# Macaron block: top-2 mixture-of-experts halves around causal-free single-head attention

A Trainium2 kernel in raw Bass, and a series of changes to it. Each change is traced through the code, then its result is given.

The kernel adds half of a top-2 expert layer to x, then attention, then a second half expert layer, with B = 4, E = 8, eight token tiles and NS = 23 expert tiles. Each engine runs its own program, and every order between engines is a semaphore count. Round f normalises x, chooses experts, ranks the pairs and builds `list_ps` with one-hot matmuls, from which come the gather index `tok` and the scatter index `place`. The pool engine gathers rows into a ring of `XG` = 4, the tensor engine multiplies split high and low parts of rows and weights, the vector and scalar engines add the bias and apply the relu, and the pool engine scatters into `z_dram[f]`. The sync queue loads inputs, expert weights, attention weights and the scattered rows, which are then added to `x`.

## The inputs

The reference program's inputs, by name, type and shape:

~~~text
L0_attn_x: float32 [4, 256, 512]
L0_attn_Wqkv: float32 [512, 384]
L0_attn_bqkv: float32 [384]
L0_attn_Wo: float32 [128, 512]
L0_attn_bo: float32 [512]
L0_ffn_W_gate: float32 [512, 8]
L0_ffn_b_gate: float32 [8]
L0_ffn_W_e: float32 [8, 512, 512]
L0_ffn_b_e: float32 [8, 512]
~~~

## The kernel

This version passes the check below. Parts that the changes do not touch are left out, as marked.

~~~python
from contextlib import ExitStack
import concourse.bass as bass
from concourse import mybir
P = 128
ALU = mybir.AluOpType
ACT = mybir.ActivationFunctionType
F32 = mybir.dt.float32
F32R = mybir.dt.float32r
BF16 = mybir.dt.bfloat16
I32 = mybir.dt.int32
U32 = mybir.dt.uint32
AX_X = mybir.AxisListType.X
EPS = 1e-5
TOP_K = 2
def macaron_kernel(nc, x_in, w_qkv, b_qkv, w_o, b_o, w_gate, b_gate, w_e, b_e, out):
    B, S, H = x_in.shape
    E, _, HO = w_e.shape
    D = w_o.shape[0]
    T = B * S
    NT = T // P
    NC = H // P
    TB = S // P
    J = NT * TOP_K
    JB = TB * TOP_K
    NS = T * TOP_K // P + E - 1
    WE = NC * H
    SCALE = float(D) ** -0.5
    HALF_MEAN = 0.5 / TOP_K
    NO_PAIR = 2 * TOP_K * T
    assert S == 2 * P and D == P and HO == H and H == 512 and NT <= 8 and NT % 2 == 0
    assert T & (T - 1) == 0
    x_rows = x_in.rearrange("b s h -> (b s) h")
    out_rows = out.rearrange("b s h -> (b s) h")
    with ExitStack() as ctx:
        def sb(name, shape, dt=F32, at=ctx):
            return at.enter_context(nc.sbuf_tensor(name, shape, dt))
        def psum(name, shape):
            return ctx.enter_context(nc.psum_tensor(name, shape, F32))
        def sem(name):
            return ctx.enter_context(nc.semaphore(name))
        xn_dram = [nc.dram_tensor(f"xn_dram{f}", [T, H], F32, kind="Internal") for f in range(2)]
        z_dram = [nc.dram_tensor(f"z_dram{f}", [TOP_K * T, H], F32, kind="Internal") for f in range(2)]
        XN = 4
        XG = 4
        YB = 4
        ZB = 2
        ZT = 6
        MR = 8
# ... lines 49 to 57 left out
        bg = sb("bg", [E, 1])
        bo_bc = sb("bo_bc", [P, H])
        bv_bc = sb("bv_bc", [P, D])
        bqk = sb("bqk", [P, 2])
        stats = sb("stats", [P, MR, 6])
        mv = sb("mv", [P, MR, 2])
# ... lines 64 to 127 left out
        ZR = [z_att, z_end]
# ... lines 129 to 141 left out
        CONSTS = 11
        ATT_LOADS = 5
# ... lines 144 to 185 left out
        z_summed = sem("z_summed")
        x_ffn = sem("x_ffn")
        bo_added = sem("bo_added")
        qk_done = sem("qk_done")
# ... lines 190 to 202 left out
        def of(kind, b):
            return [(kind, i) for i in range(TB * b, TB * (b + 1))]
        uses = [u for b in range(B) for u in of("g0", b)] + [("exp0", t) for t in range(NS)]
        uses += of("att", 0)
        norms = [u for b in range(B) for u in of("g0", b)] + of("att", 0) + of("att", 1)
        for b in range(B):
            uses += (of("att", b + 1) if b + 1 < B else []) + (of("g1", b - 1) if b else [])
            norms += (of("g1", b - 1) if b else []) + (of("att", b + 2) if b + 2 < B else [])
        norms += of("g1", B - 1)
        uses += of("g1", B - 1) + [("exp1", t) for t in range(NS)]
        use_no = {u: n for n, u in enumerate(uses)}
        norm_no = {u: n for n, u in enumerate(norms)}
        def xn_slot(n):
            return n if n < NT else n % XN
        def xn_at(n):
            s = xn_slot(n)
            return xn[:, s, :] if s < XN else xn_more[:, s - XN, :]
        def last_in_slot(n):
            return next((m for m in range(n - 1, -1, -1) if xn_slot(m) == xn_slot(n)), None)
        def stores_from(s, upto):
            return sum(1 for n in range(upto) if xn_slot(n) == s and norms[n][0] != "att")
        MARK_AT = 12
        WARM_SPLIT = 6
        WARM_ATT = 14
        WARM = [14, 12]
        AHEAD = 5
        DVE_HALVES = [1, 3, 5, 11, 12, 13, 14, 15]
        POOL_HALVES = [n for n in range(2 * E) if n not in DVE_HALVES]
        BE_ACT = [E - 2, E - 1]
        def half(w, n):
            return w[:, n * (WE // 2):(n + 1) * (WE // 2)]
        def split_lo(eng, n, done):
            eng.wait_ge(hi_made, n + 1)
            eng.tensor_tensor(half(wlo, n), half(raw, n), half(whi, n).bitcast(F32),
                              ALU.subtract).then_inc(done, 1)
        HEAD, STEP = 2, 4
        LOOPS = (NS - 1 - HEAD) // STEP
        REST = HEAD + LOOPS * STEP
        def slot_uses(ring, s):
            return sum(1 for t in range(NS) if t % ring == s)
        block = ctx.enter_context(nc.Block())
        @block.sync
        def _(sp):
            for b in range(B):
                sp.dma_start(x[:, TB * b:TB * (b + 1), :],
                             x_rows[b * S:(b + 1) * S, :].rearrange("(t p) h -> p t h", p=P)
                             ).then_inc(x_in_sem[b], 16)
            for n in range(2 * E):
                if n >= AHEAD:
                    sp.wait_ge(hi_made, n - AHEAD + 1)
                rows = w_e[n // 2].rearrange("(c p) h -> p c h", p=P)
                sp.dma_start(half(raw, n).rearrange("p (c h) -> p c h", h=H),
                             rows[:, NC // 2 * (n % 2):NC // 2 * (n % 2 + 1), :]
                             ).then_inc(raw_in[n], 16)
            sp.wait_ge(gathered[XG - 1], 16)
            sp.dma_start(wqkv[:], w_qkv.rearrange("(c p) n -> p c n", p=P)).then_inc(att_in, 16)
            sp.dma_start(wo[:], w_o).then_inc(att_in, 16)
            sp.dma_start(bqk[:], b_qkv[0:2 * D].rearrange("(j d) -> d j", j=2),
                         allow_slow_non_contiguous=True).then_inc(att_in, 16)
            sp.dma_start(bv_bc[:], b_qkv[2 * D:3 * D].partition_broadcast(P)).then_inc(att_in, 16)
            sp.dma_start(bo_bc[:], b_o.partition_broadcast(P)).then_inc(att_in, 16)
            def load_z(f, i):
                ring = (ZB, ZT)[f]
                if i == 0:
                    for s in range(YB):
                        sp.wait_ge(scattered[s], 16 * (f + 1) * slot_uses(YB, s))
                if i >= ring:
                    sp.wait_ge(x_ffn, f * NT + i - ring + 1)
                if f == 0 and i < TB:
                    for k in range(TOP_K):
                        sp.dma_start(ZR[f][:, i % ring, k, :],
                                     z_dram[f].rearrange("(k t p) h -> k t p h", k=TOP_K, p=P)[k, i]
                                     ).then_inc(z_first[i][k], 16)
                    return
                sp.dma_start(ZR[f][:, i % ring, :, :],
                             z_dram[f].rearrange("(k t p) h -> t p k h", k=TOP_K, p=P)[i]
                             ).then_inc(z_in[f][i % ring], 16)
            for i in range(NT):
                load_z(0, i)
            for i in range(min(ZT, NT)):
                load_z(1, i)
            for i in range(NT):
                sp.wait_ge(x_ffn, NT + i + 1)
                sp.dma_start(out_rows[i * P:(i + 1) * P, :], x[:, i, :]).then_inc(out_stored, 16)
                if i + ZT < NT:
                    load_z(1, i + ZT)
            sp.wait_ge(out_stored, 16 * NT)
        @block.gpsimd
        def _(pool):
            steps = [0]
            def link(ins):
                steps[0] += 1
                ins.then_inc(const_step, 1)
                pool.wait_ge(const_step, steps[0])
            pool.memset(ones_row[:], 1.0).then_inc(const_made, 1)
            link(pool.memset(ident[:], 0.0))
            pool.affine_select(out=ident[:], in_=ident[:], compare_op=ALU.not_equal, fill=1.0, base=0,
                               pattern=[[-1, P]], channel_multiplier=1).then_inc(const_made, 1)
            pool.memset(neg_half[:], -0.5).then_inc(const_made, 1)
            pool.iota(iota_e[:], pattern=[[1, E]], base=0, channel_multiplier=0,
                      allow_small_or_imprecise_dtypes=True).then_inc(const_made, 1)
            link(pool.memset(ones[:], 1.0))
            pool.affine_select(out=before[:], in_=ones[:], compare_op=ALU.is_gt, fill=0.0, base=0,
                               pattern=[[1, P]], channel_multiplier=-1).then_inc(const_made, 1)
            pool.iota(iota_r[:], pattern=[[1, P]], base=0, channel_multiplier=0,
                      allow_small_or_imprecise_dtypes=True).then_inc(const_made, 1)
            pool.iota(iota_t[:], pattern=[[1, NS]], base=0, channel_multiplier=0,
                      allow_small_or_imprecise_dtypes=True).then_inc(const_made, 1)
            pool.iota(thresh[:], pattern=[[0, E], [P, NT]], base=0, channel_multiplier=0,
                      allow_small_or_imprecise_dtypes=True).then_inc(const_made, 1)
            pool.iota(part_id[:], pattern=[[0, 1]], base=0, channel_multiplier=1,
                      allow_small_or_imprecise_dtypes=True).then_inc(const_made, 1)
            pool.iota(place_id[:].rearrange("p (t k) -> p t k", k=TOP_K), pattern=[[P, NT], [T, TOP_K]],
                      base=-NO_PAIR, channel_multiplier=0,
                      allow_small_or_imprecise_dtypes=True).then_inc(const_made, 1)
            pool.memset(zeros_e[:], 0.0).then_inc(const_made, 1)
            def deviations(kind, b):
# ... lines 320 to 326 left out
            def gather(f, t):
                if t >= XG:
                    pool.wait_ge(tp_full, use_no[(f"exp{f}", t - XG)] + 1)
                pool.indirect_dma_start(
                    out=xg[:, t % XG, :], out_offset=None, in_=xn_dram[f][:, :],
                    in_offset=bass.IndirectOffsetOnAxis(ap=tok[:, t:t + 1], axis=0)
                ).then_inc(gathered[t % XG], 16)
            def scatter(f, t):
                pool.wait_ge(yrow_made, f * NS + t + 1)
# ... lines 336 to 339 left out
            def experts(f):
                pool.wait_ge(tok_made, f + 1)
                for s in range(NT):
                    pool.wait_ge(xn_stored[s], 16 * stores_from(s, len(norms) if f else NT))
                for t in range(XG):
                    gather(f, t)
                for t in range(NS):
                    if t + XG < NS:
                        gather(f, t + XG)
                    scatter(f, t)
            def sum_z(i):
                pool.wait_ge(z_in[0][i % ZB], 16 * (i // ZB))
                z = ZR[0][:, i % ZB, :, :]
                pool.tensor_tensor(z[:, 0, :], z[:, 0, :], z[:, 1, :], ALU.add).then_inc(z_summed, 1)
            def add_bo(b):
                for i in range(TB * b, TB * (b + 1)):
                    pool.wait_ge(xn_made, norm_no[("att", i)] + 1)
                    pool.tensor_tensor(x[:, i, :], x[:, i, :], bo_bc[:], ALU.add).then_inc(bo_added, 1)
            def attention_input(b):
                for i in range(TB * b, TB * (b + 1)):
# ... lines 360 to 365 left out
            experts(0)
            pool.wait_ge(att_in, 16 * ATT_LOADS)
            deviations("att", 0)
            attention_input(1)
# ... lines 370 to 383 left out
        def _(act):
            act.dma_start(be_bc[0:1, :], b_e.rearrange("(a e) h -> a (e h)", a=1)).then_inc(be_in, 16)
            act.dma_start(wg[:], w_gate.rearrange("(c p) e -> p c e", p=P)).then_inc(gate_in, 16)
            act.dma_start(bg[:], b_gate.rearrange("(e a) -> e a", a=1),
                          allow_slow_non_contiguous=True).then_inc(gate_in, 16)
            def split_hi(n):
                act.wait_ge(raw_in[n], 16)
                act.activation(half(whi, n), half(raw, n), ACT.Copy).then_inc(hi_made, 1)
# ... lines 392 to 396 left out
            def copy_gate(f, b):
                for i in range(TB * b, TB * (b + 1)):
                    n = use_no[(f"g{f}", i)]
                    store_xn(f, i)
                    if f * B + b:
                        act.wait_ge(gate_done, f * B + b)
                    act.wait_ge(tp_full, n + 1)
                    act.activation(xt_gate[:, :, (i % TB) * P:(i % TB + 1) * P],
                                   tp_ps[n % 2][:].rearrange("p (c t) -> p c t", c=NC),
                                   ACT.Copy).then_inc(tp_copied, 1)
            def copy_logits(f, b):
                m = f * B + b
                act.wait_ge(gate_done, m + 1)
                if m:
                    act.wait_ge(logit_done, m)
                act.activation(logit_t[:], gate_ps, ACT.Identity, bias=bg[:]).then_inc(gate_copied, 1)
            def copy_att(b):
                for i in range(TB * b, TB * (b + 1)):
                    n = use_no[("att", i)]
                    if b:
                        act.wait_ge(v_done, b)
                    act.wait_ge(tp_full, n + 1)
                    act.activation(xt_att[:, :, (i % TB) * P:(i % TB + 1) * P],
                                   tp_ps[n % 2][:].rearrange("p (c t) -> p c t", c=NC),
                                   ACT.Copy).then_inc(tp_copied, 1)
            def mark_partition(f):
                act.wait_ge(in_tile_made, f + 1)
                act.activation(mark[:, 0, :, :], in_tile[:], ACT.Identity, scale=part_id[:]
                               ).then_inc(mark_made, 1)
            def experts(f):
                n0 = use_no[(f"exp{f}", 0)]
                def hi_rows(t, full, done):
                    act.wait_ge(tp_full, full)
                    if done is not None:
                        act.wait_ge(exp_done, done)
                    act.activation(xt_hi[:, t % 2, :], tp_ps[(n0 + t) % 2][:], ACT.Copy
                                   ).then_inc(tp_copied, 1)
                def relu(t, made, sent):
                    act.wait_ge(ypre_made, made)
                    if sent is not None:
                        act.wait_ge(scattered[t % YB], sent)
                    act.activation(yrow[:, t % YB, :], ypre[:, t % 2, :], ACT.Relu,
                                   scale=HALF_MEAN).then_inc(yrow_made, 1)
                def sent(t):
                    return 16 * (f * slot_uses(YB, t % YB) + t // YB)
                def tile(t):
                    if t + 1 < NS:
                        hi_rows(t + 1, n0 + t + 2, f * NS + t or None)
                    relu(t, f * NS + t + 1, sent(t) or None)
                hi_rows(0, n0 + 1, None)
                for t in range(HEAD + STEP):
                    tile(t)
                with act.Fori(1, LOOPS) as r:
                    for j in range(STEP):
                        t = HEAD + j
                        hi_rows(t + 1, r * STEP + (n0 + t + 2), r * STEP + (f * NS + t))
                        relu(t, r * STEP + (f * NS + t + 1), r * (16 * STEP // YB) + sent(t))
                for t in range(REST, NS):
                    tile(t)
            def copy_qk(b):
# ... lines 457 to 459 left out
                for j in range(2):
                    act.activation(qk[:, j, :], qk_ps[:, j * S:(j + 1) * S], ACT.Identity,
                                   bias=bqk[:, j:j + 1]).then_inc(qk_copied, 1)
            def softmax(b):
                act.wait_ge(nmax_made, b + 1)
# ... lines 465 to 473 left out
                if b:
                    copy_logits(0, b - 1)
                copy_gate(0, b)
                for n in range(2 * b + 1 if b else 0, 2 * b + 3):
                    split_hi(n)
            copy_logits(0, B - 1)
            for n in range(2 * B + 1, MARK_AT):
                split_hi(n)
            mark_partition(0)
            for n in range(MARK_AT, 2 * E):
                split_hi(n)
            for e in BE_ACT:
                act.wait_ge(be_done, e + 1)
                act.activation(be_bc[:, e * H:(e + 1) * H], be_ps[e % len(be_ps)][:], ACT.Copy
                               ).then_inc(be_copied_act, 1)
            experts(0)
            act.wait_ge(att_in, 16 * ATT_LOADS)
            copy_att(0)
            copy_qk(0)
            for b in range(B):
                if b + 1 < B:
                    copy_att(b + 1)
                softmax(b)
                if b >= 2:
                    copy_logits(1, b - 2)
                if b + 1 < B:
                    copy_qk(b + 1)
                act.wait_ge(pt_done, b + 1)
                if b:
                    act.wait_ge(ot_done, b)
                act.activation(pt[:].rearrange("p t s -> p (t s)"), sp_ps[:], ACT.Copy
                               ).then_inc(pt_copied, 1)
                act.wait_ge(ot_done, b + 1)
                act.activation(ot, sp_ps[:, 0:S], ACT.Copy).then_inc(ot_copied, 1)
                if b:
                    copy_gate(1, b - 1)
            copy_logits(1, B - 2)
            copy_gate(1, B - 1)
            copy_logits(1, B - 1)
            mark_partition(1)
            experts(1)
        @block.tensor
        def _(pe):
            def warm_up(n, bank=rk_ps):
                for _ in range(n):
                    pe.matmul(bank[:], ones[:], ones[:].unsqueeze(1).broadcast_to([P, 4, P]),
                              start=True, stop=True)
            def broadcast_be(e):
                if e >= len(be_ps):
                    pe.wait_ge(be_copied, e - len(be_ps) + 1)
                pe.matmul(be_ps[e % len(be_ps)][:], ones_row[:], be_bc[0:1, e * H:(e + 1) * H],
                          start=True, stop=True).then_inc(be_done, 1)
            def transpose_xn(kind, b):
                for i in range(TB * b, TB * (b + 1)):
                    n, m = use_no[(kind, i)], norm_no[(kind, i)]
                    pe.wait_ge(xn_made, m + 1)
                    if n >= 2:
                        if n - 2 in exp_uses:
                            pe.wait_ge(xt_made, exp_uses[n - 2] + 1)
                        else:
                            pe.wait_ge(tp_copied, n - 1)
                    for c in range(NC):
                        last = pe.transpose(tp_ps[n % 2][:, c * P:(c + 1) * P],
                                            xn_at(m)[:, c * P:(c + 1) * P], ident[:])
                    last.then_inc(tp_full, 1)
# ... lines 539 to 552 left out
            def count(f, b):
                pe.wait_ge(onehot_made, f * B + b + 1)
                if b:
                    pe.wait_ge(rank_read, f * (B + 1) + b)
                elif f:
                    pe.wait_ge(rank_read, B + 1)
                for i in range(TB * b, TB * (b + 1)):
                    for k in range(TOP_K):
                        pe.matmul(rank[:, i, :], before[:], onehot[:, i, k, :],
                                  start=(i == 0 and k == 0), stop=False, skip_group_check=True)
                        rest = onehot[:, i, k, :].unsqueeze(1).broadcast_to([P, NT - i, E])
                        last = pe.matmul(rank[:, i + 1:NT + 1, :], ones[:], rest,
                                         start=False, stop=(i == NT - 1 and k == TOP_K - 1),
                                         skip_group_check=True)
                last.then_inc(rank_done, 1)
            def token_list(f):
                pe.wait_ge(mark_made, 2 * (f + 1))
                for j in range(J):
                    if j % JB == 0:
                        pe.wait_ge(row_hot_made, (f * J + j) // JB + 1)
                    last = pe.matmul(list_ps, row_hot[:, j, :], mark[:, :, j, :],
                                     start=(j == 0), stop=(j == J - 1))
                last.then_inc(list_done, 1)
                warm_up(WARM[f])
            def experts(f):
                n0 = use_no[(f"exp{f}", 0)]
                def transposes(t, landed, free_sem, free):
                    pe.wait_ge(gathered[t % XG], landed)
                    pe.wait_ge(free_sem, free)
                    for c in range(NC):
                        last = pe.transpose(tp_ps[(n0 + t) % 2][:, c * P:(c + 1) * P],
                                            xg[:, t % XG, c * P:(c + 1) * P], ident[:])
                    last.then_inc(tp_full, 1)
                def product(t, tile_no, made, read):
                    e = pe.value_load(eid[0:1, bass.ds(tile_no, 1)], min_val=0, max_val=E - 1)
                    pe.wait_ge(xt_made, made)
                    if read is not None:
                        pe.wait_ge(ypre_made, read)
                    n = 0
                    for rows, w in ((xt_hi, whi), (xt_hi, wlo), (xt_lo, whi)):
                        for c in range(NC):
                            last = pe.matmul(y_ps[t % 2][:], rows[:, t % 2, c * P:(c + 1) * P],
                                             w[:, bass.ds(e * WE + c * H, H)],
                                             start=(n == 0), stop=(n == 3 * NC - 1))
                            n += 1
                    last.then_inc(exp_done, 1)
                def landed(t):
                    return 16 * (f * slot_uses(XG, t % XG) + t // XG + 1)
                def tile(t):
                    if t + 1 < NS:
                        if t:
                            transposes(t + 1, landed(t + 1), xt_made, f * NS + t)
                        else:
                            transposes(t + 1, landed(t + 1), tp_copied, n0)
                    product(t, t, f * NS + t + 1, f * NS + t - 1 if f or t >= 2 else None)
                transposes(0, landed(0), tp_copied, n0 - 1)
                pe.wait_ge(eid_made, f + 1)
                if f == 0:
                    warm_up(WARM_SPLIT)
                    pe.wait_ge(lo_made_dve, len(DVE_HALVES))
                    pe.wait_ge(lo_made_pool, len(POOL_HALVES))
                    pe.wait_ge(be_copied, E - len(BE_ACT))
                    pe.wait_ge(be_copied_act, len(BE_ACT))
                for t in range(HEAD):
                    tile(t)
                with pe.Fori(0, LOOPS) as r:
                    for j in range(STEP):
                        t = HEAD + j
                        transposes(t + 1, r * (16 * STEP // XG) + landed(t + 1), xt_made,
                                   r * STEP + (f * NS + t))
                        product(t, r * STEP + t, r * STEP + (f * NS + t + 1), r * STEP + (f * NS + t - 1))
                for t in range(REST, NS):
                    tile(t)
            def project_qk(b):
                pe.wait_ge(tp_copied, use_no[("att", TB * (b + 1) - 1)] + 1)
                if b:
                    pe.wait_ge(qk_copied, 2 * b)
# ... lines 630 to 668 left out
            def project_out(b):
# ... lines 670 to 673 left out
                for q in range(TB):
                    pe.matmul(y_ps[q][:], ot[:, q * P:(q + 1) * P], wo[:], start=True, stop=True
                              ).then_inc(wo_done, 1)
            pe.wait_ge(const_made, CONSTS)
            warm_up(6)
            pe.wait_ge(be_in, 16)
            biases = list(range(E))
# ... lines 681 to 683 left out
                transpose_xn("g0", b)
                if b:
                    transpose_logits(0, b - 1)
                broadcast_be(biases.pop(0))
                if b == 0:
                    pe.wait_ge(gate_in, 32)
                gate(0, b)
                if b:
                    count(0, b - 1)
            broadcast_be(biases.pop(0))
            transpose_logits(0, B - 1)
            count(0, B - 1)
            broadcast_be(biases.pop(0))
            token_list(0)
            experts(0)
            pe.wait_ge(z_first[0][0], 16)
            warm_up(WARM_ATT)
            pe.wait_ge(att_in, 16 * ATT_LOADS)
            transpose_xn("att", 0)
            warm_up(2)
            project_qk(0)
            project_v(0)
            for b in range(B):
                if b + 1 < B:
                    transpose_xn("att", b + 1)
                scores(b)
                if b >= 2:
                    gate(1, b - 2)
                if b + 1 < B:
                    project_qk(b + 1)
                if b >= 2:
# ... lines 715 to 725 left out
            transpose_logits(1, B - 2)
            warm_up(3, v_ps)
            transpose_xn("g1", B - 1)
            count(1, B - 2)
# ... lines 730 to 735 left out
        def _(dve):
            steps = [0]
            def step(ins):
                steps[0] += 1
                ins.then_inc(dve_step, 1)
                return steps[0]
            def link(ins):
                dve.wait_ge(dve_step, step(ins))
            def copy_be(e):
                dve.wait_ge(be_done, e + 1)
                dve.tensor_copy(be_bc[:, e * H:(e + 1) * H], be_ps[e % len(be_ps)][:]).then_inc(be_copied, 1)
            def moments(kind, b):
                n = norm_no[(kind, TB * b)]
                s = n % MR
                read = [step(dve.bn_stats(stats[:, s + i, :], x[:, TB * b + i, :])) for i in range(TB)]
                for i in range(TB):
                    dve.wait_ge(dve_step, read[i])
                    last = step(dve.bn_aggr(mv[:, s + i, :], stats[:, s + i, :]))
                dve.wait_ge(dve_step, last)
                if n >= MR:
                    dve.wait_ge(rstd_made, (n - MR) // TB + 1)
                dve.tensor_scalar(var_eps[:, s:s + TB], mv[:, s:s + TB, 1], EPS, None,
                                  ALU.add).then_inc(var_made, 1)
            def normalise(kind, b):
                for i in range(TB * b, TB * (b + 1)):
                    n = norm_no[(kind, i)]
                    s = n % MR
                    if last_in_slot(n) is not None:
                        dve.wait_ge(tp_full, use_no[norms[last_in_slot(n)]] + 1)
                        if stores_from(xn_slot(n), n):
                            dve.wait_ge(xn_stored[xn_slot(n)], 16 * stores_from(xn_slot(n), n))
                    dve.wait_ge(rstd_made, n // TB + 1)
                    dve.tensor_scalar(xn_at(n), x[:, i, :], mv[:, s, 0:1], rstd[:, s:s + 1],
                                      ALU.subtract, ALU.mult).then_inc(xn_made, 1)
            def choose(f, b):
                m = f * B + b
                dve.wait_ge(logit_done, m + 1)
                tops = [step(dve.max(top[:, i, :], logit_ps[:, i, :])) for i in range(TB)]
                for i in range(TB):
                    dve.wait_ge(dve_step, tops[i])
                    last = dve.max_index(topi[:, i, :], top[:, i, :], logit_ps[:, i, :])
                    if i + 1 < TB:
                        step(last)
                last.then_inc(logit_read, 1)
                dve.wait_ge(logit_read, m + 1)
                link(dve.tensor_copy(topf[:], topi[:, :, 0:TOP_K]))
                dve.tensor_tensor(onehot[:, TB * b:TB * (b + 1), :, :],
                                  iota_e[:].unsqueeze(1).unsqueeze(1).broadcast_to([P, TB, TOP_K, E]),
                                  topf[:].unsqueeze(3).broadcast_to([P, TB, TOP_K, E]),
                                  ALU.is_equal).then_inc(onehot_made, 1)
            def pair_columns(b):
                return slice(JB * b, JB * (b + 1))
# ... lines 788 to 797 left out
            def rank_to_int(b):
                return dve.tensor_copy(rank_u[:, pair_columns(b)], rank_f[:, pair_columns(b)])
            def rank_row(b):
                return dve.tensor_single_scalar(slot_r[:, pair_columns(b)], rank_u[:, pair_columns(b)],
                                                P - 1, ALU.bitwise_and)
            def rank_tile(b):
                return dve.tensor_single_scalar(rank_t[:, pair_columns(b)], rank_u[:, pair_columns(b)],
                                                P.bit_length() - 1, ALU.logical_shift_right)
            def split_rank(f, b):
                pick_rank(f, b)
                dve.wait_ge(rank_read, f * (B + 1) + b + 1)
                link(sum_rank(b))
                link(rank_to_int(b))
                rank_row(b).then_inc(row_made, 1)
                step(rank_tile(b))
            def row_hots(f, b):
                dve.wait_ge(row_made, f * B + b + 1)
                dve.tensor_tensor(row_hot[:, pair_columns(b), :],
                                  iota_r[:].unsqueeze(1).broadcast_to([P, JB, P]),
                                  slot_r[:, pair_columns(b)].unsqueeze(2).broadcast_to([P, JB, P]),
                                  ALU.is_equal).then_inc(row_hot_made, 1)
            def route(f, halves_left):
                pick_rank(f, B - 1)
                dve.tensor_tensor(above[:], rank[:, NT, :].unsqueeze(2).broadcast_to([P, E, NT]),
                                  thresh[:], ALU.is_gt).then_inc(rank_read, 1)
                dve.wait_ge(rank_read, (f + 1) * (B + 1))
                rank_step = step(sum_rank(B - 1))
                tile_step = step(dve.tensor_reduce(ntile[:], above[:], AX_X, ALU.add))
                dve.wait_ge(dve_step, rank_step)
                rank_step = step(rank_to_int(B - 1))
                dve.wait_ge(dve_step, tile_step)
                tile_step = step(dve.tensor_tensor_scan(incl[:], ntile[:], zeros_e[:], 0.0, ALU.add, ALU.add))
                dve.wait_ge(dve_step, rank_step)
                rank_row(B - 1).then_inc(row_made, 1)
                dve.wait_ge(dve_step, tile_step)
                tile_step = step(dve.tensor_tensor(excl[:], incl[:], ntile[:], ALU.subtract))
                rank_step = step(rank_tile(B - 1))
                dve.wait_ge(dve_step, tile_step)
                link(dve.tensor_tensor(picked[:], onehot[:], excl[:].unsqueeze(1).unsqueeze(1)
                                       .broadcast_to([P, NT, TOP_K, E]), ALU.mult))
                link(dve.tensor_reduce(start_t[:], picked[:].rearrange("p t k e -> p (t k) e"), AX_X, ALU.add))
                link(dve.tensor_tensor(slot_t[:], start_t[:], rank_t[:], ALU.add))
                dve.tensor_tensor(in_tile[:], iota_t[:].unsqueeze(1).broadcast_to([P, J, NS]),
                                  slot_t[:].unsqueeze(2).broadcast_to([P, J, NS]), ALU.is_equal
                                  ).then_inc(in_tile_made, 1)
                dve.wait_ge(in_tile_made, f + 1)
                dve.tensor_tensor(mark[:, 1, :, :], in_tile[:],
                                  place_id[:].unsqueeze(2).broadcast_to([P, J, NS]),
                                  ALU.mult).then_inc(mark_made, 1)
                row_hots(f, B - 1)
                link(dve.tensor_tensor(passed[:], iota_t[0:1, :].unsqueeze(2).broadcast_to([1, NS, E]),
                                       incl[0:1, :].unsqueeze(1).broadcast_to([1, NS, E]), ALU.is_ge))
                link(dve.tensor_reduce(eid_f[:], passed[:], AX_X, ALU.add))
                dve.tensor_scalar(eid[:], eid_f[:], float(E - 1), None, ALU.min).then_inc(eid_made, 1)
                dve.wait_ge(list_done, f + 1)
                link(dve.tensor_scalar(place_lo[:], list_ps[:, 0, :], float(NO_PAIR), None, ALU.add))
                link(dve.tensor_tensor(place[:], list_ps[:, 1, :], place_lo[:], ALU.add))
                dve.tensor_single_scalar(tok[:], place[:], T - 1, ALU.bitwise_and).then_inc(tok_made, 1)
                for n in halves_left:
                    split_lo(dve, n, lo_made_dve)
            def experts(f):
                n0 = use_no[(f"exp{f}", 0)]
                def lo_rows(t, copied):
                    dve.wait_ge(tp_copied, copied)
                    dve.tensor_tensor(xt_lo[:, t % 2, :], tp_ps[(n0 + t) % 2][:],
                                      xt_hi[:, t % 2, :].bitcast(F32), ALU.subtract).then_inc(xt_made, 1)
                def bias(t, tile_no, done, used):
                    e = dve.value_load(eid[0:1, bass.ds(tile_no, 1)], min_val=0, max_val=E - 1)
                    dve.wait_ge(exp_done, done)
                    if used is not None:
                        dve.wait_ge(yrow_made, used)
                    dve.tensor_tensor(ypre[:, t % 2, :], y_ps[t % 2][:],
                                      be_bc[:, bass.ds(e * H, H)], ALU.add).then_inc(ypre_made, 1)
                def tile(t):
                    if t + 1 < NS:
                        lo_rows(t + 1, n0 + t + 2)
                    bias(t, t, f * NS + t + 1, f * NS + t - 1 if f or t >= 2 else None)
                dve.wait_ge(eid_made, f + 1)
                lo_rows(0, n0 + 1)
                for t in range(HEAD):
                    tile(t)
                with dve.Fori(0, LOOPS) as r:
                    for j in range(STEP):
                        t = HEAD + j
                        lo_rows(t + 1, r * STEP + (n0 + t + 2))
                        bias(t, r * STEP + t, r * STEP + (f * NS + t + 1), r * STEP + (f * NS + t - 1))
                for t in range(REST, NS):
                    tile(t)
            def add_z(f, i):
                if f == 0 and i < TB:
                    for k in range(TOP_K):
                        dve.wait_ge(z_first[i][k], 16)
                        done = dve.tensor_tensor(x[:, i, :], x[:, i, :], ZR[0][:, i % ZB, k, :], ALU.add)
                        if k + 1 < TOP_K:
                            link(done)
                    done.then_inc(x_ffn, 1)
                elif f == 0:
                    dve.wait_ge(z_summed, i - TB + 1)
                    z = ZR[0][:, i % ZB, 0, :]
                    dve.tensor_tensor(x[:, i, :], x[:, i, :], z, ALU.add).then_inc(x_ffn, 1)
                else:
                    dve.wait_ge(z_in[1][i % ZT], 16 * (i // ZT + 1))
                    link(dve.tensor_tensor(x[:, i, :], x[:, i, :], ZR[1][:, i % ZT, 0, :], ALU.add))
                    dve.tensor_tensor(x[:, i, :], x[:, i, :], ZR[1][:, i % ZT, 1, :], ALU.add
                                      ).then_inc(x_ffn, 1)
            def add_z_batch(b):
                for i in range(TB * b, TB * (b + 1)):
                    add_z(0, i)
                dve.wait_ge(x_ffn, TB * (b + 1))
            def add_bv(b):
                dve.wait_ge(v_done, b + 1)
                if b >= 2:
                    dve.wait_ge(ot_done, b - 1)
                dve.tensor_tensor(v_ring[b % 2][:], v_ps[:, 0:TB * D].rearrange("p (t d) -> p t d", t=TB),
                                  bv_bc[:].unsqueeze(1).broadcast_to([P, TB, D]), ALU.add
                                  ).then_inc(v_made, 1)
            biases = [e for e in range(E) if e not in BE_ACT]
            for b in range(B):
                dve.wait_ge(x_in_sem[b], 16)
                moments("g0", b)
                if b:
                    normalise("g0", b - 1)
            normalise("g0", B - 1)
            for _ in range(2):
                copy_be(biases.pop(0))
            dve.wait_ge(const_made, CONSTS)
            todo = list(DVE_HALVES)
            for b in range(B):
                copy_be(biases.pop(0))
                if b:
                    split_rank(0, b - 1)
                choose(0, b)
                if b + 1 < B:
                    split_lo(dve, todo.pop(0), lo_made_dve)
                if b:
                    row_hots(0, b - 1)
            route(0, todo)
            experts(0)
            add_z_batch(0)
            moments("att", 0)
            normalise("att", 0)
            add_z_batch(1)
            moments("att", 1)
            normalise("att", 1)
            dve.wait_ge(att_in, 16 * ATT_LOADS)
            add_bv(0)
            for b in range(B):
                dve.wait_ge(score_done, b + 1)
                if b:
                    dve.wait_ge(prob_made, TB * b)
                link(dve.tensor_reduce(smax[:], sp_ps[:].rearrange("p (q k) -> p q k", q=TB), AX_X, ALU.max))
                dve.tensor_scalar(nmax[:], smax[:], -SCALE, None, ALU.mult).then_inc(nmax_made, 1)
                if b:
                    dve.wait_ge(x_att, TB * b)
                    moments("g1", b - 1)
                if b + 2 < B:
                    add_z_batch(b + 2)
                if b:
                    normalise("g1", b - 1)
                if b + 2 < B:
                    moments("att", b + 2)
                if b + 1 < B:
                    add_bv(b + 1)
                if b + 2 < B:
                    normalise("att", b + 2)
                if b >= 2:
                    choose(1, b - 2)
                if b >= 3:
                    split_rank(1, b - 3)
                    row_hots(1, b - 3)
                dve.wait_ge(prob_made, TB * (b + 1))
                link(dve.reciprocal(pinv[:], psumrow[:]))
                for q in range(TB):
                    i = TB * b + q
                    dve.wait_ge(bo_added, i + 1)
                    dve.wait_ge(wo_done, i + 1)
                    dve.scalar_tensor_tensor(out=x[:, i, :], in0=y_ps[q][:], scalar=pinv[:, q:q + 1],
                                             in1=x[:, i, :], op0=ALU.mult, op1=ALU.add).then_inc(x_att, 1)
            dve.wait_ge(x_att, TB * B)
            moments("g1", B - 1)
            normalise("g1", B - 1)
            choose(1, B - 2)
            split_rank(1, B - 3)
            row_hots(1, B - 3)
            split_rank(1, B - 2)
            row_hots(1, B - 2)
            choose(1, B - 1)
            route(1, [])
            experts(1)
            for i in range(NT):
                add_z(1, i)
_INS = ['L0_attn_x', 'L0_attn_Wqkv', 'L0_attn_bqkv', 'L0_attn_Wo', 'L0_attn_bo',
        'L0_ffn_W_gate', 'L0_ffn_b_gate', 'L0_ffn_W_e', 'L0_ffn_b_e']
def kernel(**inputs):
    import numpy as _np
    import concourse.bacc as _bacc
    from concourse import mybir as _mybir
    from concourse.bass_utils import run_bass_kernel_spmd as _run
    nc = _bacc.Bacc("TRN2", target_bir_lowering=False, num_devices=1)
    arrays, args = {}, []
    for name in _INS:
        a = _np.ascontiguousarray(inputs[name])
        arrays[f"in_{name}_dram"] = a
        args.append(nc.dram_tensor(f"in_{name}_dram", a.shape, _mybir.dt.from_np(a.dtype),
                                   kind="ExternalInput").ap())
    out = nc.dram_tensor("out_0_dram", inputs['L0_attn_x'].shape, _mybir.dt.float32,
# ... lines 1004 to 1008 left out
~~~

## The check

Each version is built for the chip and then run in the instruction-level simulator with its race detector on. The run must end, and the outputs must be finite and agree with the reference within bounds. A version can fail by a data race (a PSUM bank conflict among them), a semaphore race, a deadlock, NaN or inf, wrong values, a read of memory that it has not written, or a refusal by the build. The simulator fills memory that was never written with NaN and refuses most reads of bytes that still belong to an earlier tile.

## Change 1, to the kernel above

~~~diff
--- before.py
+++ after.py
@@ -221,7 +221,7 @@
             return next((m for m in range(n - 1, -1, -1) if xn_slot(m) == xn_slot(n)), None)
         def stores_from(s, upto):
             return sum(1 for n in range(upto) if xn_slot(n) == s and norms[n][0] != "att")
-        MARK_AT = 12
+        MARK_AT = 14
         WARM_SPLIT = 6
         WARM_ATT = 14
         WARM = [14, 12]
@@ -257,10 +257,6 @@
             sp.wait_ge(gathered[XG - 1], 16)
             sp.dma_start(wqkv[:], w_qkv.rearrange("(c p) n -> p c n", p=P)).then_inc(att_in, 16)
             sp.dma_start(wo[:], w_o).then_inc(att_in, 16)
-            sp.dma_start(bqk[:], b_qkv[0:2 * D].rearrange("(j d) -> d j", j=2),
-                         allow_slow_non_contiguous=True).then_inc(att_in, 16)
-            sp.dma_start(bv_bc[:], b_qkv[2 * D:3 * D].partition_broadcast(P)).then_inc(att_in, 16)
-            sp.dma_start(bo_bc[:], b_o.partition_broadcast(P)).then_inc(att_in, 16)
             def load_z(f, i):
                 ring = (ZB, ZT)[f]
                 if i == 0:
@@ -486,6 +482,11 @@
                 act.wait_ge(be_done, e + 1)
                 act.activation(be_bc[:, e * H:(e + 1) * H], be_ps[e % len(be_ps)][:], ACT.Copy
                                ).then_inc(be_copied_act, 1)
+            act.wait_ge(gathered[XG - 1], 16)
+            act.dma_start(bqk[:], b_qkv[0:2 * D].rearrange("(j d) -> d j", j=2),
+                          allow_slow_non_contiguous=True).then_inc(att_in, 16)
+            act.dma_start(bv_bc[:], b_qkv[2 * D:3 * D].partition_broadcast(P)).then_inc(att_in, 16)
+            act.dma_start(bo_bc[:], b_o.partition_broadcast(P)).then_inc(att_in, 16)
             experts(0)
             act.wait_ge(att_in, 16 * ATT_LOADS)
             copy_att(0)
~~~

The change moves the loads of `bqk`, `bv_bc` and `bo_bc` from the sync queue to the scalar queue behind a wait on `gathered[XG - 1]`, and raises `MARK_AT` to 14. Two things are to be checked: whether the gathers behind `gathered[XG - 1]` need nothing that the scalar engine does after that wait, and whether `att_in` reaches `16 * ATT_LOADS` only when all five loads have landed.

`experts(0)` on the pool engine waits for `tok_made` at 1 and for `xn_stored`, then issues `gather(0, 0)` to `gather(0, 3)` before its first `scatter`. With `t` below `XG` = 4 the `tp_full` wait is skipped. `tok` follows `list_done`, and `token_list(0)` needs `mark_made` at 2. The scalar engine's direct shares are the eight `store_xn(0, i)` calls in `copy_gate` and `mark_partition(0)`, and the routing also needs its copies in `copy_gate` and `copy_logits`; all are ahead of its new wait. `MARK_AT` = 14 puts `split_hi(12)` and `split_hi(13)` first. Their loads wait only for `hi_made` at 8 and 9, and the vector engine needs `hi_made` at 6 before `in_tile_made`. So the fourth gather needs no later scalar work.

`wqkv` and `wo` add 32 to `att_in`, and the three moved loads add 48: 80 in all, which is `16 * ATT_LOADS`. The Trainium skill's page "DMA: Bandwidth & Descriptors" warns that transfers sharing a semaphore can fill each other's partial counts. Here the wait equals the whole sum, so it passes only when all five have landed, whichever queue issued them.

Verdict: it passes the check.

Result: the version passed the check.

## Change 2, to the kernel above

~~~diff
--- before.py
+++ after.py
@@ -608,7 +608,6 @@
                 transposes(0, landed(0), tp_copied, n0 - 1)
                 pe.wait_ge(eid_made, f + 1)
                 if f == 0:
-                    warm_up(WARM_SPLIT)
                     pe.wait_ge(lo_made_dve, len(DVE_HALVES))
                     pe.wait_ge(lo_made_pool, len(POOL_HALVES))
                     pe.wait_ge(be_copied, E - len(BE_ACT))
@@ -696,7 +695,7 @@
             broadcast_be(biases.pop(0))
             token_list(0)
             experts(0)
-            pe.wait_ge(z_first[0][0], 16)
+            pe.wait_ge(z_in[0][0], 16)
             warm_up(WARM_ATT)
             pe.wait_ge(att_in, 16 * ATT_LOADS)
             transpose_xn("att", 0)
~~~

The change drops `warm_up(WARM_SPLIT)` from the tensor engine's `experts(0)` and makes the wait before `warm_up(WARM_ATT)` use `z_in[0][0]` instead of `z_first[0][0]`. Two things are to be checked: whether `z_in[0][0]` reaches 16 without work that the tensor engine issues after that wait, and whether the remaining waits order every `product` after the writes of `whi`, `wlo` and `be_bc`.

`load_z(0, i)` raises `z_first` for `i` below `TB` = 2, so the first load that adds to `z_in[0][0]` is `load_z(0, 2)`. It waits for `x_ffn` at 2 - 2 + 1 = 1. That count comes from `add_z(0, 0)`, which the vector engine runs after its `experts(0)` and which waits for `z_first[0][0]`, `z_first[0][1]` and its own first add. Those loads wait for `scattered`, that is, for the 23 tiles of `experts(0)`, whose transposes and products the tensor engine issues before the changed wait. So `z_in[0][0]` reaches 16 without anything behind that wait. Only `warm_up(WARM_ATT)` and the work behind it start later.

The dropped `warm_up(WARM_SPLIT)` multiplies `ones` into `rk_ps` and raises no semaphore. The four waits after it remain. `lo_made_dve` at 8 includes `split_lo` of half 15, which waited for `hi_made` at 16, so all of `whi` is written. With `lo_made_pool` at 8 all sixteen halves of `wlo` are written. `be_copied` at 6 and `be_copied_act` at 2 cover the eight parts of `be_bc`. Each `product`, and each `bias` behind its `exp_done`, follows them.

Verdict: it passes the check.

Result: the version passed the check.

## Change 3, to the kernel above

~~~diff
--- before.py
+++ after.py
@@ -486,6 +486,10 @@
                 act.wait_ge(be_done, e + 1)
                 act.activation(be_bc[:, e * H:(e + 1) * H], be_ps[e % len(be_ps)][:], ACT.Copy
                                ).then_inc(be_copied_act, 1)
+            act.dma_start(bqk[:], b_qkv[0:2 * D].rearrange("(j d) -> d j", j=2),
+                          allow_slow_non_contiguous=True).then_inc(att_in, 16)
+            act.dma_start(bv_bc[:], b_qkv[2 * D:3 * D].partition_broadcast(P)).then_inc(att_in, 16)
+            act.dma_start(bo_bc[:], b_o.partition_broadcast(P)).then_inc(att_in, 16)
             experts(0)
             act.wait_ge(att_in, 16 * ATT_LOADS)
             copy_att(0)
@@ -510,7 +514,6 @@
             copy_logits(1, B - 2)
             copy_gate(1, B - 1)
             copy_logits(1, B - 1)
-            mark_partition(1)
             experts(1)
         @block.tensor
         def _(pe):
@@ -566,7 +569,7 @@
                                          skip_group_check=True)
                 last.then_inc(rank_done, 1)
             def token_list(f):
-                pe.wait_ge(mark_made, 2 * (f + 1))
+                pe.wait_ge(mark_made, f + 1)
                 for j in range(J):
                     if j % JB == 0:
                         pe.wait_ge(row_hot_made, (f * J + j) // JB + 1)
~~~

The change adds scalar-queue loads of `bqk`, `bv_bc` and `bo_bc` beside the existing ones, removes `mark_partition(1)`, and lowers the `mark_made` wait in `token_list` to `f + 1`. Two things are to be checked: whether `att_in` at `16 * ATT_LOADS` means that every attention load has landed, and whether `token_list(f)` reads `mark` only after both its halves hold round `f`'s values.

`att_in` is now raised by eight loads, five on the sync queue and three on the scalar queue, 128 in all, while the waits still ask for 80. Such a wait can pass with loads still in flight, and `bqk`, `bv_bc` and `bo_bc` are each written twice. This is a fault, but a later one. The sync loads wait for `gathered[XG - 1]`, and the `att_in` waits follow `route(0)` or `experts(0)`, which need `list_done` from `token_list(0)`.

`token_list(0)` now waits for `mark_made` at 1. Two engines raise it in round 0: the scalar engine after writing `mark[:, 0, :, :]` in `mark_partition(0)`, and the vector engine after writing `mark[:, 1, :, :]` in `route`. Both start from `in_tile_made` at 1, and nothing orders one before the other. Either increment satisfies the wait, yet the matmul reads `mark[:, :, j, :]`, both halves. If the vector engine is first, the part-id half may still be unwritten.

In round 1 the wait for 2 is already met by round 0's increments, and without `mark_partition(1)` the first half is stale. The wait in `token_list(0)` is met first: a semaphore race.

Verdict: it fails with a semaphore race.

Result: the version failed with a semaphore race.

~~~text
SemaphoreRace: PE (I-1172) waits for semaphore $153 mark_made >= 1, which can be met by DVE (I-2711) (incremented it to 1) and also by Activation (I-694) (incremented it to 2): on hardware the wait may pass after either.
~~~

## Change 4, to the kernel above

~~~diff
--- before.py
+++ after.py
@@ -257,10 +257,6 @@
             sp.wait_ge(gathered[XG - 1], 16)
             sp.dma_start(wqkv[:], w_qkv.rearrange("(c p) n -> p c n", p=P)).then_inc(att_in, 16)
             sp.dma_start(wo[:], w_o).then_inc(att_in, 16)
-            sp.dma_start(bqk[:], b_qkv[0:2 * D].rearrange("(j d) -> d j", j=2),
-                         allow_slow_non_contiguous=True).then_inc(att_in, 16)
-            sp.dma_start(bv_bc[:], b_qkv[2 * D:3 * D].partition_broadcast(P)).then_inc(att_in, 16)
-            sp.dma_start(bo_bc[:], b_o.partition_broadcast(P)).then_inc(att_in, 16)
             def load_z(f, i):
                 ring = (ZB, ZT)[f]
                 if i == 0:
~~~

The change deletes the three sync-queue loads that fill `bqk`, `bv_bc` and `bo_bc`, leaving those of `wqkv` and `wo`. Two things are to be checked: whether `att_in` reaches the `16 * ATT_LOADS` for which several engines wait, and whether `bqk`, `bv_bc` and `bo_bc` are written before `copy_qk`, `add_bv` and `add_bo` read them.

`ATT_LOADS` is 5, matching the five loads that raised `att_in` by 16 each. Two are left, `wqkv` and `wo`, so the count stops at 32. The pool engine waits for 80 after `experts(0)`, before `deviations("att", 0)`. The scalar engine waits for 80 before `copy_att(0)`, and the tensor engine before `transpose_xn("att", 0)`. None of these three can pass.

The vector engine finishes `add_z_batch(0)` and `moments("att", 0)`, then `normalise("att", 0)` asks for `rstd_made` at 8 // 2 + 1 = 5, with the pool's `deviations("att", 0)` held behind its own wait. `x_ffn` stands at 2, since `add_z(0, 2)` comes after that `normalise`. The sync queue passes `load_z(0, 3)` and stops in `load_z(0, 4)`, which needs `x_ffn` at 4 - 2 + 1 = 3.

The readers of the three buffers are stopped too. `copy_qk(0)` and `add_bv(0)` stand behind waits for 80, and `add_bo` needs `xn_made` at 9, which only `normalise("att", 0)` could give. The unfilled buffers are never read; all engines are parked and the run cannot end.

Verdict: it deadlocks.

Result: the version deadlocked.

~~~text
DeadlockException: Deadlock detected!
simulate(): machine quiescent with 6 timeline(s) still parked — deadlock:
  The program has branches, so an instruction said to be still to come may never run.
  Core 0: PL is stuck at I-371 (EventSemaphore, just before kernel.py:321): attention_weights_loaded (Sem122) is 32 and must be >= 80. Everything found on this core that adds to it has run; SP I-85 (DMACopy, kernel.py:259) is the last in program order.
  Core 0: PE is stuck at I-1698 (EventSemaphore, just before kernel.py:532): attention_weights_loaded (Sem122) is 32 and must be >= 80. Everything found on this core that adds to it has run; SP I-85 (DMACopy, kernel.py:259) is the last in program order.
[cut]
~~~

## Change 5, to the kernel above

~~~diff
--- before.py
+++ after.py
@@ -884,15 +884,8 @@
                 for t in range(REST, NS):
                     tile(t)
             def add_z(f, i):
-                if f == 0 and i < TB:
-                    for k in range(TOP_K):
-                        dve.wait_ge(z_first[i][k], 16)
-                        done = dve.tensor_tensor(x[:, i, :], x[:, i, :], ZR[0][:, i % ZB, k, :], ALU.add)
-                        if k + 1 < TOP_K:
-                            link(done)
-                    done.then_inc(x_ffn, 1)
-                elif f == 0:
-                    dve.wait_ge(z_summed, i - TB + 1)
+                if f == 0:
+                    dve.wait_ge(z_summed, i + 1)
                     z = ZR[0][:, i % ZB, 0, :]
                     dve.tensor_tensor(x[:, i, :], x[:, i, :], z, ALU.add).then_inc(x_ffn, 1)
                 else:
@@ -933,12 +926,10 @@
                     row_hots(0, b - 1)
             route(0, todo)
             experts(0)
-            add_z_batch(0)
-            moments("att", 0)
-            normalise("att", 0)
-            add_z_batch(1)
-            moments("att", 1)
-            normalise("att", 1)
+            for b in range(2):
+                add_z_batch(b)
+                moments("att", b)
+                normalise("att", b)
             dve.wait_ge(att_in, 16 * ATT_LOADS)
             add_bv(0)
             for b in range(B):
@@ -980,8 +971,8 @@
             split_rank(1, B - 3)
             row_hots(1, B - 3)
             split_rank(1, B - 2)
+            choose(1, B - 1)
             row_hots(1, B - 2)
-            choose(1, B - 1)
             route(1, [])
             experts(1)
             for i in range(NT):
~~~

The change makes `add_z(0, i)` take every tile from `z_summed`, folds two batches into a loop, and moves `choose(1, B - 1)` before `row_hots(1, B - 2)`. Two things are to be checked: whether `sum_z` raises `z_summed` for each tile, the first `TB` included, before anything that depends on its `add_z`, and whether `logit_done` for `choose(1, B - 1)` needs no `row_hot_made` from `row_hots(1, B - 2)`.

In the kernel above, `add_z(0, 2)` waits for `z_summed` at `i - TB + 1` = 1, so the first increment belongs to `sum_z(2)`. The first two tiles are loaded under `z_first` and were added without the pool engine. The pool program is unchanged: after `experts(0)` it runs `deviations("att", 0)` and then `attention_input(1)`, whose batch is tiles 2 and 3.

Now `add_z(0, 0)` asks for `z_summed` at 1 while it is 0. It stands in `add_z_batch(0)`, ahead of `moments("att", 0)`, which makes the `var_eps` that `deviations("att", 0)` serves. The pool engine cannot pass that point to raise `z_summed`, and the vector engine cannot reach `moments`. A second circle lies behind it: `sum_z(2)` needs `z_in[0][0]` at 16, `load_z(0, 2)` needs `x_ffn` at 1, and that comes from `add_z(0, 0)`.

`row_hots` reads `slot_r`, and `choose` writes `top`, `topi`, `topf` and `onehot`. `row_hot_made` is awaited in `token_list`, while `count` waits for `onehot_made` and `rank_read`. That swap lies far behind the point where both engines stop.

Verdict: it deadlocks.

Result: the version deadlocked.

~~~text
DeadlockException: Deadlock detected!
simulate(): machine quiescent with 15 timeline(s) still parked — deadlock:
  Core 0: DVE waits for PL, PL waits for DVE.
  The program has branches, so an instruction said to be still to come may never run.
  Core 0: DVE is stuck at I-2919 (TensorTensor, kernel.py:890): z_summed (Sem183) is 0 and must be >= 1. PL I-377 (TensorTensor, kernel.py:353) would add 1, but comes 2
~~~
